# A change to a kernel

A Trainium2 kernel in Tile for eight cores. Each change is traced through the code before it is run; then its result is given, and at the end why.

## The inputs

From the reference program:

~~~python
kernel_name = 'mk_decoder_preln_d1_seqx_r4_60fcab'
~~~

The reference program's inputs, by name, type and shape, before any split over the cores:

~~~text
x: bfloat16 [2, 1024, 256]
ctx_768: bfloat16 [2, 77, 192]
L0_attn_Wq: bfloat16 [256, 256]
L0_attn_Wk: bfloat16 [256, 256]
L0_attn_Wv: bfloat16 [256, 256]
L0_attn_Wo: bfloat16 [256, 256]
L0_attn_last_k_init: bfloat16 [63, 16, 16]
L0_attn_last_v_init: bfloat16 [63, 16, 16]
L0_xattn_w_q: bfloat16 [256, 1024]
L0_xattn_w_k: bfloat16 [192, 1024]
L0_xattn_w_v: bfloat16 [192, 1024]
L0_xattn_w_out: bfloat16 [1024, 256]
L0_xattn_b_out: bfloat16 [256]
L0_ffn_shared_w1: bfloat16 [256, 1024]
L0_ffn_shared_b1: bfloat16 [1024]
L0_ffn_shared_w2: bfloat16 [1024, 256]
L0_ffn_shared_b2: bfloat16 [256]
L0_ffn_router_w: bfloat16 [256, 8]
L0_ffn_router_b: bfloat16 [8]
L0_ffn_exp_w1: bfloat16 [8, 256, 1024]
L0_ffn_exp_b1: bfloat16 [8, 1024]
L0_ffn_exp_w2: bfloat16 [8, 1024, 256]
L0_ffn_exp_b2: bfloat16 [8, 256]
~~~

## The kernel

This version passes the check below. Parts that the changes do not touch are left out, as marked.

~~~python
import concourse.bass as bass
import concourse.tile as tile
from concourse import mybir
from concourse.replica_groups import PhysicalAddress, get_dma_mask_from_physical, logical_to_physical_core_id
F32 = mybir.dt.float32
BF = mybir.dt.bfloat16
FP16 = mybir.dt.float16
I32 = mybir.dt.int32
U32 = mybir.dt.uint32
ET = mybir.EngineType
ACT = mybir.ActivationFunctionType
ALU = mybir.AluOpType
AX = mybir.AxisListType
PSUM = bass.MemoryType.PSUM
NEG = -1e30
def input_shard_spec():
    return {}
def kernel(tc, ins, outs):
    nc = tc.nc
    out = outs[0]
    x_d = ins["x"][:, :, :].flatten_outer_dims()
    with tc.tile_pool(name="cst", bufs=1) as cst, \
         tc.tile_pool(name="wk", bufs=1) as wk, \
         tc.tile_pool(name="rot", bufs=3) as rot:
        ab_cm = tc.tile_pool(name="ab", bufs=1)
        ab = ab_cm.__enter__()
        ones = cst.tile([128, 128], BF, name="ones")
        nc.vector.memset(ones[:], 1.0)
        psum_cm = tc.tile_pool(name="psum", bufs=8, space=PSUM)
        psum = psum_cm.__enter__()
        def bank(name="bk"):
            return psum.tile([128, 512], F32, tag="b", name=name)
        def bankh(name="bh"):
            return psum.tile([128, 1024], BF, tag="b", name=name)
        wrhs = ones[:, 0:1].to_broadcast([128, 512])
        def warm(n):
            wb = bank("wb")
            for _ in range(n):
                nc.tensor.matmul(wb[:], lhsT=ones[:], rhs=wrhs, start=True, stop=True, skip_group_check=True)
        wqkvo = {n: ab.tile([128, 2, 256], BF, name=f"ld{n}") for n in ("Wq", "Wk", "Wv", "Wo")}
        def load_w(eng, n):
            eng.dma_start(out=wqkvo[n][:], in_=ins[f"L0_attn_{n}"][:, :].rearrange("(t p) d -> p t d", p=128))
        load_w(nc.scalar, "Wq")
        load_w(nc.scalar, "Wk")
        kinit = ab.tile([64, 256], BF, name="kinit")
        vinit = ab.tile([128, 256], BF, name="vinit")
        nc.vector.memset(vinit[:], 0.0)
        pid = nc.sync.partition_id()
        xb = ab.tile([128, 2, 256], BF, name="xb")
        nc.sync.dma_start(out=xb[:], in_=x_d[bass.ds(pid * 256, 256), :].rearrange("(t p) d -> p t d", p=128))
        xh = ab.tile([64, 256], BF, name="xh")
# ... lines 52 to 56 left out
        ctx2 = ab.tile([77, 2, 192], BF, name="ctx2")
        nc.sync.dma_start(out=ctx2[:], in_=ins["ctx_768"][:, :, :].rearrange("b s c -> s b c"))
        wk2 = ab.tile([96, 2, 1024], BF, name="wk2")
        wv2 = ab.tile([96, 2, 1024], BF, name="wv2")
        nc.sync.dma_start(out=wk2[:], in_=ins["L0_xattn_w_k"][:, :].rearrange("(k p) o -> p k o", p=96))
        nc.sync.dma_start(out=wv2[:], in_=ins["L0_xattn_w_v"][:, :].rearrange("(k p) o -> p k o", p=96))
        wq2 = ab.tile([128, 2, 1024], BF, name="wq2")
        nc.sync.dma_start(out=wq2[:], in_=ins["L0_xattn_w_q"][:, :].rearrange("(k p) o -> p k o", p=128))
        wo2 = ab.tile([128, 8, 256], BF, name="wo2")
# ... lines 66 to 70 left out
        b1blk = cst.tile([128, 9, 128], BF, name="b1blk")
        b2e = cst.tile([128, 256], BF, name="b2e")
        ident = cst.tile([128, 128], BF, name="ident")
        mhalf = cst.tile([128, 3], F32, name="mhalf")
        shift = ab.tile([128, 128], BF, name="shift")
        maskT = ab.tile([128, 64], BF, name="maskT")
        kinit_p = ab.tile([128, 16, 32], BF, name="kinit_p")
        shf = ab.tile([128, 128], BF, name="shf")
        maskQ = ab.tile([128, 128], BF, name="maskQ")
        VA = ab.tile([128, 4, 16, 17], BF, name="VA")
# ... lines 81 to 93 left out
        fsel = cst.tile([128, 8], F32, name="fsel")
        bsel = cst.tile([128, 8], F32, name="bsel")
        mvA = ab.tile([128, 3, 2], F32, name="mvA")
        rsA = ab.tile([128, 3], F32, name="rsA")
# ... lines 98 to 105 left out
        for n in ("Wq", "Wk"):
            wT[n] = ab.tile([128, 2, 16, 32], BF, name=f"T{n}")
            nc.vector.memset(wT[n][:], 0.0)
        for n in ("Wv", "Wo"):
            wT[n] = ab.tile([128, 2, 256], BF, name=f"T{n}")
        flag = cst.tile([128, 1], F32, name="flag")
        nc.vector.tensor_copy(flag[:], fsel[:, bass.ds(pid_v, 1)])
        bfl = cst.tile([128, 1], F32, name="bfl")
        nc.vector.tensor_copy(bfl[:], bsel[:, bass.ds(pid_v, 1)])
        bigflag = cst.tile([128, 1], F32, name="bigflag")
        nc.vector.tensor_scalar(bigflag[:], flag[:], 1e30, None, op0=ALU.mult)
        nbfl = cst.tile([128, 1], F32, name="nbfl")
        nc.vector.tensor_scalar(nbfl[:], bfl[:], -1.0, 1.0, op0=ALU.mult, op1=ALU.add)
        nc.vector.tensor_scalar(shf[:], shift[:], flag[:], None, op0=ALU.mult)
        def ln_stats(mv, src, np_, name):
            st = rot.tile([128, 6], F32, tag="st", name=f"st_{name}")
            nc.vector.bn_stats(st[0:np_, :], src)
            nc.vector.bn_aggr(mv, st[0:np_, :])
        def ln_eps(rs, var):
            nc.vector.tensor_scalar(rs, var, 1e-5, None, op0=ALU.add)
        def ln_pow(rs):
            nc.gpsimd.tensor_tensor(rs, rs, mhalf[:, 0:1], ALU.pow)
        def ln_apply(dst, src, mu, rs):
            nc.vector.tensor_scalar(dst, src, mu, rs, op0=ALU.subtract, op1=ALU.mult)
        xn = ab.tile([128, 2, 256], BF, name="xn")
        xnh = ab.tile([128, 256], BF, name="xnh")
        nc.vector.memset(xnh[:], 0.0)
        xnT = ab.tile([128, 2, 320], BF, name="xnT")
        stA = [ab.tile([128, 6], F32, name=f"stA{i}") for i in range(3)]
# ... lines 135 to 139 left out
        ln_pow(rsA[:, 0:1])
        nc.vector.tensor_scalar(rsA[:, 1:2], mvA[:, 1, 1:2], 1e-5, bigflag[:], op0=ALU.add, op1=ALU.add)
        ln_pow(rsA[:, 1:2])
        nc.vector.bn_stats(stA[2][:], xb[:, 1, :])
# ... lines 144 to 151 left out
        def w_tr(n):
            pt = bankh(f"pt_{n}")
            for k in range(2):
                for o in range(2):
                    nc.tensor.transpose(pt[:, k * 256 + o * 128:k * 256 + o * 128 + 128],
                                        wqkvo[n][:, o, k * 128:(k + 1) * 128], ident[:])
            if n in ("Wq", "Wk"):
                src = pt[:, 0:512].rearrange("p (k h d) -> p k h d", k=2, d=16)
                if n == "Wq":
                    nc.scalar.activation(wT[n][:, :, :, 0:16], src, ACT.Copy, scale=0.25)
                else:
                    nc.scalar.copy(wT[n][:, :, :, 0:16], src)
            else:
                nc.scalar.copy(wT[n][:].rearrange("p a b -> p (a b)"), pt[:, 0:512])
        pt = bankh("pt_mask")
        for u in range(2):
            nc.tensor.transpose(pt[64 * u:64 * u + 64, 0:128], maskT[:], ident[:])
        nc.scalar.copy(maskQ[:], pt[:, 0:128])
        w_tr("Wq")
        w_tr("Wk")
        def x_tr(t):
            pt = bankh(f"pt_xn{t}")
            ptv = pt[:, 0:256].rearrange("p (k n) -> p k n", k=2)
            for k in range(2):
                nc.tensor.transpose(ptv[:, k, :], xn[:, t, k * 128:(k + 1) * 128], ident[:])
            nc.scalar.copy(xnT[:, :, 64 + 128 * t:192 + 128 * t], ptv)
        def x_trh():
            pt = bankh("pt_xnh")
            ptv = pt[:, 0:256].rearrange("p (k n) -> p k n", k=2)
            for k in range(2):
                nc.tensor.transpose(ptv[:, k, :], xnh[:, k * 128:(k + 1) * 128], ident[:])
            nc.vector.tensor_copy(xnT[:, :, 0:64], ptv[:, :, 0:64])
        QT = ab.tile([128, 4, 256], BF, name="QT")
        KT = ab.tile([128, 4, 320], BF, name="KT")
        V = {}
        def head_w(n, k, i):
            return wT[n][:, k, 4 * i:4 * i + 4, :].rearrange("p a b -> p (a b)")
        def a_q(t):
            pq = bank(f"pq{t}")
            for i in range(4):
                for k in range(2):
                    nc.tensor.matmul(pq[:, 128 * i:128 * i + 128], lhsT=head_w("Wq", k, i),
                                     rhs=xnT[:, k, 64 + 128 * t:192 + 128 * t], start=(k == 0), stop=(k == 1))
            nc.scalar.copy(QT[:, :, 128 * t:128 * t + 128], pq[:].rearrange("p (i n) -> p i n", i=4))
        def a_k(t):
            pk = bank(f"pk{t}")
            for i in range(4):
                for k in range(2):
                    nc.tensor.matmul(pk[:, 128 * i:128 * i + 128], lhsT=head_w("Wk", k, i),
                                     rhs=xnT[:, k, 64 + 128 * t:192 + 128 * t], start=(k == 0), stop=(k == 1))
            dst, src = KT[:, :, 64 + 128 * t:192 + 128 * t], pk[:].rearrange("p (i n) -> p i n", i=4)
            if t == 0:
                nc.vector.tensor_copy(dst, src)
            else:
                nc.scalar.copy(dst, src)
        def a_kh():
            pk = bank("pkh")
            for i in range(4):
                o = pk[:, 64 * i:64 * i + 64]
                for k in range(2):
                    nc.tensor.matmul(o, lhsT=head_w("Wk", k, i), rhs=xnT[:, k, 0:64], start=(k == 0), stop=(k == 1))
                nc.tensor.matmul(o, lhsT=kinit_p[:, 4 * i:4 * i + 4, :].rearrange("p a b -> p (a b)"),
                                 rhs=shf[:, 0:64], start=False, stop=True, skip_group_check=True)
            nc.scalar.copy(KT[:, :, 0:64], pk[:, 0:256].rearrange("p (i n) -> p i n", i=4))
        def a_v(c):
            pv = bank(f"pv{c}")
            for b in (2 * c, 2 * c + 1):
                o = pv[:, (b % 2) * 256:(b % 2) * 256 + 256]
                for k in range(2):
                    nc.tensor.matmul(o, lhsT=xnT[:, k, 64 * b:64 * b + 128], rhs=wT["Wv"][:, k, :],
                                     start=(k == 0), stop=(k == 1 and b > 0))
                if b == 0:
                    nc.tensor.matmul(o, lhsT=shf[:], rhs=vinit[:], start=False, stop=True)
            nc.scalar.copy(VA[:, 2 * c:2 * c + 2, :, 0:16], pv[:].rearrange("p (b h d) -> p b h d", b=2, d=16))
        maskQ4 = maskQ[:].unsqueeze(1).to_broadcast([128, 4, 128])
        maskT8 = maskT[:].unsqueeze(1).to_broadcast([128, 8, 64])
        def a_smask(t, rs=range(4)):
            V.setdefault(("s1", t), [])
            for r in rs:
                bk = bank(f"s1_{t}{r}")
                nc.tensor.matmul(bk[:], lhsT=ident[:], rhs=maskQ4, start=True, stop=True, skip_group_check=True)
                V["s1", t].append(bk)
        def a_scores(t):
            s1 = V["s1", t]
            for i in range(4):
                for u in range(2):
                    b = 2 * t + u
                    for r in range(4):
                        nc.tensor.matmul(s1[r][64 * u:64 * u + 64, 128 * i:128 * i + 128],
                                         lhsT=QT[32 * r:32 * r + 32, i, 64 * b:64 * b + 64],
                                         rhs=KT[32 * r:32 * r + 32, i, 64 * b:64 * b + 128],
                                         start=False, stop=True, skip_group_check=True)
        def a_max(t):
            s1 = V["s1", t]
            negm = ab.tile([128, 4, 4], BF, name=f"negm{t}")
            for r in range(4):
                nc.vector.tensor_reduce(out=negm[:, r, :], in_=s1[r][:].rearrange("p (i k) -> p i k", i=4), axis=AX.X,
                                        op=ALU.max, negate=True)
            V["negm", t] = negm
        def a_pmask(t, rs):
            for r in rs:
                bk = bank(f"s2_{t}{r}")
                nc.tensor.matmul(bk[:], lhsT=ident[:], rhs=maskT8, start=True, stop=True, skip_group_check=True)
                V["s2", t, r] = bk
        def a_probs(t):
            negm = V["negm", t]
            PT = ab.tile([128, 4, 4, 2, 64], BF, name=f"PT{t}")
            s2 = [V["s2", t, r] for r in range(4)]
            for r in range(4):
                for i in range(4):
                    nc.tensor.matmul(s2[r][:, 128 * i:128 * i + 128], lhsT=negm[:, r, i:i + 1].to_broadcast([128, 128]),
                                     rhs=ident[:], start=False, stop=True, skip_group_check=True)
            for i in range(4):
                for u in range(2):
# ... lines 266 to 272 left out
        def a_exp(t):
            for r in range(4):
                nc.scalar.activation(V["PT", t][:, r].rearrange("p i u q -> p (i u q)"), V["s2", t, r][:], ACT.Exp)
        def a_out(t):
            PT = V["PT", t]
            po = bank(f"po{t}")
            pov = po[:, 0:272].rearrange("p (h d) -> p h d", d=17)
            for r in range(4):
                for i in range(4):
                    h = 4 * i + r
                    for u in range(2):
                        nc.tensor.matmul(pov[64 * u:64 * u + 64, h, :], lhsT=PT[:, r, i, u, :], rhs=VA[:, 2 * t + u, h, :],
                                         start=True, stop=True, skip_group_check=True)
            V["pov", t] = pov
        def a_norm(t):
            pov = V["pov", t]
            rc = rot.tile([128, 16], F32, tag="rc", name=f"rc{t}")
            nc.vector.reciprocal(rc[:], pov[:, :, 16])
            ao = ab.tile([128, 16, 16], BF, name=f"ao{t}")
            nc.vector.tensor_tensor(ao[:], pov[:, :, 0:16], rc[:].unsqueeze(2).to_broadcast([128, 16, 16]), ALU.mult)
            V["ao", t] = ao
        def a_tr(t):
            ao = V["ao", t]
            pt = bankh(f"pt_ao{t}")
            aof = ao[:].rearrange("p h d -> p (h d)")
            for k in range(2):
                nc.tensor.transpose(pt[:, k * 128:(k + 1) * 128], aof[:, k * 128:(k + 1) * 128], ident[:])
            aoT = ab.tile([128, 2, 128], BF, name=f"aoT{t}")
            nc.vector.tensor_copy(aoT[:].rearrange("p a b -> p (a b)"), pt[:, 0:256])
            V["aoT", t] = aoT
        def a_res(t):
            py = bank(f"py{t}")
            nc.tensor.matmul(py[:, 0:256], lhsT=ident[:], rhs=xb[:, t, :], start=True, stop=False)
            V["x2", t] = py
        def a_proj(t):
            aoT, py = V["aoT", t], V["x2", t]
            for k in range(2):
                nc.tensor.matmul(py[:, 0:256], lhsT=aoT[:, k, :], rhs=wT["Wo"][:, k, :], start=False, stop=(k == 1))
        def a_keep(t):
            py = V["x2", t]
            x2b = ab.tile([128, 256], F32, name=f"x2b_{t}")
            nc.vector.tensor_tensor(x2b[:], py[:, 0:256], bo_bc[:], ALU.add)
            hi = ab.tile([128, 256], BF, name=f"x2hi_{t}")
            nc.gpsimd.tensor_copy(hi[:], x2b[:])
            lo = ab.tile([128, 256], BF, name=f"x2lo_{t}")
            nc.gpsimd.tensor_tensor(lo[:], x2b[:], hi[:], ALU.subtract)
            V["hl", t] = (hi, lo)
        def ln_s(t, src, tag):
            mv = rot.tile([128, 2], F32, tag="mv", name=f"mv_{tag}{t}")
            rs = rot.tile([128, 1], F32, tag="rs", name=f"rs_{tag}{t}")
            ln_stats(mv[:], src, 128, f"{tag}{t}")
            ln_eps(rs[:], mv[:, 1:2])
            ln_pow(rs[:])
            V["ln", t] = (src, mv, rs)
        def ln_p(t, tag):
            src, mv, rs = V["ln", t]
            xn_ = (wk if tag == "c" else ab).tile([128, 256], BF, name=f"xn{tag}_{t}")
            ln_apply(xn_[:], src, mv[:, 0:1], rs[:])
            V["xn" + tag, t] = xn_
        def ln_b(t, dstT, tag):
            xn_ = V["xn" + tag, t]
            pt = bankh(f"pt_xn{tag}{t}")
            for k in range(2):
                nc.tensor.transpose(pt[:, k * 128:(k + 1) * 128], xn_[:, k * 128:(k + 1) * 128], ident[:])
            nc.scalar.copy(dstT[:, :, 128 * t:128 * t + 128], pt[:, 0:256].rearrange("p (k n) -> p k n", k=2))
        xn2T = ab.tile([128, 2, 256], BF, name="xn2T")
        xn3T = wk.tile([128, 2, 256], BF, name="xn3T")
        ctxs = ab.tile([77, 192], BF, name="ctxs")
        ctxT = ab.tile([96, 2, 128], BF, name="ctxT")
        KT2 = ab.tile([128, 8, 128], BF, name="KT2")
        VA2 = ab.tile([77, 16, 65], BF, name="VA2")
        def ctx_sel():
            nc.gpsimd.memset(ctxT[:], 0.0)
            nc.gpsimd.memset(VA2[:, :, 64:65], 1.0)
            nc.gpsimd.tensor_scalar(ctxs[:], ctx2[:, 0, :], nbfl[0:77, :], None, op0=ALU.mult)
            nc.vector.scalar_tensor_tensor(ctxs[:], ctx2[:, 1, :], bfl[0:77, :], ctxs[:], op0=ALU.mult, op1=ALU.add)
        def ctx_tr():
            pt = bankh("pt_ctx")
            for k in range(2):
                nc.tensor.transpose(pt[0:96, k * 128:k * 128 + 77], ctxs[:, k * 96:(k + 1) * 96], ident[0:77, 0:77])
            nc.scalar.copy(ctxT[:, :, 0:77], pt[0:96, 0:256].rearrange("p (k n) -> p k n", k=2)[:, :, 0:77])
        def ctx_k(jj):
            pk = bank(f"pk2_{jj}")
            for j4 in range(4):
                j = jj * 4 + j4
                for k in range(2):
                    nc.tensor.matmul(pk[:, j4 * 128:(j4 + 1) * 128], lhsT=wk2[:, k, j * 128:(j + 1) * 128], rhs=ctxT[:, k, :],
                                     start=(k == 0), stop=(k == 1))
            nc.scalar.copy(KT2[:, jj * 4:(jj + 1) * 4, :].rearrange("p a b -> p (a b)"), pk[:])
        def ctx_v(jj):
            pv = bank(f"pv2_{jj}")
            for k in range(2):
                nc.tensor.matmul(pv[0:77, :], lhsT=ctxT[:, k, 0:77], rhs=wv2[:, k, jj * 512:(jj + 1) * 512],
                                 start=(k == 0), stop=(k == 1))
            nc.scalar.copy(VA2[:, jj * 8:(jj + 1) * 8, 0:64], pv[0:77, :].rearrange("p (h d) -> p h d", d=64))
        lstrict = cst.tile([128, 128], BF, name="lstrict")
        pat = cst.tile([128, 8, 256], BF, name="pat")
        iota = cst.tile([128, 512], FP16, name="iota")
        iota1 = cst.tile([128, 256], FP16, name="iota1")
        iota8 = cst.tile([128, 8], F32, name="iota8")
        ones8 = cst.tile([128, 8], F32, name="ones8")
        def route_consts():
            nc.gpsimd.affine_select(out=lstrict[:], in_=ones[:], pattern=[[1, 128]], compare_op=ALU.is_gt,
                                    fill=0.0, base=0, channel_multiplier=-1)
            nc.gpsimd.memset(pat[:], 1.0)
            nc.gpsimd.affine_select(out=pat[:], in_=pat[:], pattern=[[-1, 8], [0, 256]], compare_op=ALU.is_equal,
                                    fill=0.0, base=0, channel_multiplier=1)
            nc.gpsimd.iota(iota1[:], pattern=[[1, 256]], base=1, channel_multiplier=0, allow_small_or_imprecise_dtypes=True)
            nc.gpsimd.iota(iota[:], pattern=[[1, 512]], base=1, channel_multiplier=0, allow_small_or_imprecise_dtypes=True)
            nc.gpsimd.iota(iota8[:], pattern=[[1, 8]], base=0, channel_multiplier=0, allow_small_or_imprecise_dtypes=True)
            nc.gpsimd.memset(ones8[:], 1.0)
            nc.gpsimd.memset(euler[:], 2.718281828459045)
        def b_q(t):
            QT2 = ab.tile([128, 8, 128], BF, name=f"QT2_{t}")
            for jj in range(2):
                pq = bank(f"pq2_{t}{jj}")
                for j4 in range(4):
                    j = jj * 4 + j4
                    for k in range(2):
                        nc.tensor.matmul(pq[:, j4 * 128:(j4 + 1) * 128], lhsT=wq2[:, k, j * 128:(j + 1) * 128],
                                         rhs=xn2T[:, k, 128 * t:128 * t + 128], start=(k == 0), stop=(k == 1))
                dst = QT2[:, jj * 4:(jj + 1) * 4, :].rearrange("p a b -> p (a b)")
                if jj == 0 or t == 0:
                    nc.scalar.activation(dst, pq[:], ACT.Copy, scale=0.125)
                else:
                    nc.vector.tensor_scalar(dst, pq[:], 0.125, None, op0=ALU.mult)
            V["QT2", t] = QT2
        def b_scores(t):
            QT2 = V["QT2", t]
            negm = ab.tile([128, 2, 8], BF, name=f"negmx{t}")
# ... lines 403 to 414 left out
        def b_probs(t, jj):
            QT2, negm = V["QT2", t], V["negmx", t]
            if jj == 0:
                V["P2", t] = ab.tile([77, 2, 8, 128], BF, name=f"P2_{t}")
            P2 = V["P2", t]
            for jj in (jj,):
                s2 = [bank(f"x2_{t}{jj}{r}") for r in range(2)]
                for r in range(2):
                    for j4 in range(4):
                        j = jj * 4 + j4
                        nc.tensor.matmul(s2[r][:, j4 * 128:(j4 + 1) * 128], lhsT=negm[:, r, j:j + 1].to_broadcast([128, 128]),
                                         rhs=ident[:], start=(j4 == 0), stop=True, skip_group_check=True)
                for j4 in range(4):
                    j = jj * 4 + j4
# ... lines 429 to 431 left out
                V["x2s", t, jj] = s2
        def b_exp(t, jj, r):
            nc.scalar.activation(V["P2", t][:, r, jj * 4:jj * 4 + 4, :].rearrange("p a b -> p (a b)"),
                                 V["x2s", t, jj][r][0:77, :], ACT.Exp)
        def b_out(t, g):
            P2 = V["P2", t]
            if g == 0:
                V["ao2", t] = ab.tile([128, 16, 64], BF, name=f"ao2_{t}")
                V["ao2T", t] = ab.tile([128, 8, 128], BF, name=f"ao2T_{t}")
            rc2 = ab.tile([128, 4], F32, name=f"rc2_{t}{g}")
            po = bank(f"po2_{t}{g}")
            pov = po[:, 0:260].rearrange("p (h d) -> p h d", d=65)
            for hh in range(4):
                h = 4 * g + hh
                nc.tensor.matmul(pov[:, hh, :], lhsT=P2[:, h % 2, h // 2, :], rhs=VA2[:, h, :], start=True, stop=True,
                                 skip_group_check=True)
            V["po2", t, g] = (pov, rc2)
        def b_norm2(t, gs):
            for g in gs:
                pov, rc2 = V["po2", t, g]
                nc.vector.reciprocal(rc2[:], pov[:, :, 64])
            for g in gs:
                pov, rc2 = V["po2", t, g]
                nc.vector.tensor_tensor(V["ao2", t][:, 4 * g:4 * g + 4, :], pov[:, :, 0:64],
                                        rc2[:].unsqueeze(2).to_broadcast([128, 4, 64]), ALU.mult)
        def b_tr(t, g):
            ao2, ao2T = V["ao2", t], V["ao2T", t]
            ao2f = ao2[:].rearrange("p h d -> p (h d)")
            pt = bankh(f"pt_ao2{t}{g}")
            for j in range(4):
                nc.tensor.transpose(pt[:, j * 128:(j + 1) * 128], ao2f[:, (4 * g + j) * 128:(4 * g + j + 1) * 128], ident[:])
            V["pt2", t, g] = pt
        def b_ev(t, g, eng):
            dst = V["ao2T", t][:, 4 * g:4 * g + 4, :].rearrange("p a b -> p (a b)")
            (nc.scalar.copy if eng == "a" else nc.vector.tensor_copy)(dst, V["pt2", t, g][:, 0:512])
        def b_res(t):
            hi, lo = V["hl", t]
            py = bank(f"py2_{t}")
            nc.tensor.matmul(py[:, 0:256], lhsT=ident[:], rhs=hi[:], start=True, stop=False)
            nc.tensor.matmul(py[:, 0:256], lhsT=ident[:], rhs=lo[:], start=False, stop=False)
            V["x3", t] = py
        def b_proj(t, g):
            ao2T, py = V["ao2T", t], V["x3", t]
            for j in range(4 * g, 4 * g + 4):
                nc.tensor.matmul(py[:, 0:256], lhsT=ao2T[:, j, :], rhs=wo2[:, j, :], start=False, stop=(j == 7))
        acc = [None, None]
        acc_hl = [wk.tile([128, 256], BF, name=f"acc_{n}") for n in ("hi", "lo")]
        def acc_split():
            nc.gpsimd.tensor_copy(acc_hl[0][:], acc[1][:])
            nc.gpsimd.tensor_tensor(acc_hl[1][:], acc[1][:], acc_hl[0][:], ALU.subtract)
        def b_keep(t):
            acc[t] = wk.tile([128, 256], F32, name=f"acc{t}")
            nc.vector.tensor_tensor(acc[t][:], V["x3", t][:, 0:256], sb2_bc[:], ALU.add)
        M = wk.tile([128, 2, 8], BF, name="M")
        O = wk.tile([128, 2, 2, 8], F32, name="O")
        comb = wk.tile([128, 2, 128], BF, name="comb")
        nc.gpsimd.memset(comb[:], 0.0)
        wsel = wk.tile([128, 2, 2], F32, name="wsel")
        def router(t):
            pr = bank(f"pr{t}")
            for k in range(2):
                nc.tensor.matmul(pr[:, 0:8], lhsT=xn3T[:, k, 128 * t:128 * t + 128], rhs=rw[:, k, :], start=(k == 0), stop=(k == 1))
            V["pr", t] = pr
        lgt = wk.tile([128, 2, 8], F32, name="lgt")
        m8t = wk.tile([128, 2, 8], F32, name="m8t")
        ixt = wk.tile([128, 2, 8], U32, name="ixt")
        ixf = wk.tile([128, 2, 2], F32, name="ixf")
        lgm = wk.tile([128, 2, 9], F32, name="lgm")
        pw = wk.tile([128, 2, 9], F32, name="pw")
        euler = cst.tile([128, 18], F32, name="euler")
        def router_max(t):
            nc.vector.tensor_tensor(lgt[:, t, :], V["pr", t][:, 0:8], rb_bc[:], ALU.add)
            nc.vector.max(m8t[:, t, :], lgt[:, t, :])
        def router_idx(t):
            nc.vector.max_index(ixt[:, t, :], m8t[:, t, :], lgt[:, t, :])
            nc.vector.tensor_copy(ixf[:, t, :], ixt[:, t, 0:2])
        def router_sel(t):
            for a in range(2):
                nc.vector.tensor_scalar(O[:, t, a, :], iota8[:], ixf[:, t, a:a + 1], None, op0=ALU.is_equal)
            nc.vector.tensor_tensor(M[:, t, :], O[:, t, 0, :], O[:, t, 1, :], ALU.add)
        def router_exp(t):
            nc.vector.tensor_scalar(lgm[:, t, 0:8], lgt[:, t, :], m8t[:, t, 0:1], None, op0=ALU.subtract)
            nc.vector.tensor_scalar(lgm[:, t, 8:9], m8t[:, t, 1:2], m8t[:, t, 0:1], None, op0=ALU.subtract)
            nc.gpsimd.tensor_tensor(pw[:, t, :], euler[:, 0:9], lgm[:, t, :], ALU.pow)
        def router_w():
            zz = wk.tile([128, 2], F32, name="zz")
            dn = wk.tile([128, 2], F32, name="dn")
            nc.vector.tensor_reduce(out=zz[:], in_=pw[:, :, 0:8], axis=AX.X, op=ALU.add)
            e2 = pw[:, :, 8]
            nc.vector.scalar_tensor_tensor(dn[:], zz[:], 1e-9, e2, op0=ALU.mult, op1=ALU.add)
            nc.vector.tensor_scalar(dn[:], dn[:], 1.0, None, op0=ALU.add)
            nc.vector.reciprocal(wsel[:, :, 0], dn[:])
            nc.vector.tensor_tensor(wsel[:, :, 1], wsel[:, :, 0], e2, ALU.mult)
            for t in range(2):
                ctmp = rot.tile([128, 8], F32, tag="ctmp", name=f"ctmp{t}")
                nc.vector.tensor_scalar(ctmp[:], O[:, t, 0, :], wsel[:, t, 0:1], None, op0=ALU.mult)
                nc.vector.scalar_tensor_tensor(comb[:, t, 0:8], O[:, t, 1, :], wsel[:, t, 1:2], ctmp[:], op0=ALU.mult, op1=ALU.add)
        def bcast_row(name, src, n):
            t = cst.tile([128, n], BF, name=name)
            nc.sync.dma_start(out=t[:], in_=src.partition_broadcast(128))
            return t
        bo_bc = bcast_row("bo_bc", ins["L0_xattn_b_out"][:], 256)
        sb2_bc = bcast_row("sb2_bc", ins["L0_ffn_shared_b2"][:], 256)
        rb_bc = bcast_row("rb_bc", ins["L0_ffn_router_b"][:], 8)
        rw = cst.tile([128, 2, 8], BF, name="rw")
        nc.sync.dma_start(out=rw[:], in_=ins["L0_ffn_router_w"][:, :].rearrange("(k p) e -> p k e", p=128))
        nc.sync.dma_start(out=b1blk[0:8, 0:8, :], in_=ins["L0_ffn_exp_b1"][:, :].rearrange("e (t p) -> t e p", p=128))
        nc.sync.dma_start(out=b1blk[0:8, 8, :], in_=ins["L0_ffn_shared_b1"][:].rearrange("(t p) -> t p", p=128))
        nc.sync.dma_start(out=b2e[0:8, :], in_=ins["L0_ffn_exp_b2"][:, :])
        sw1 = cst.tile([128, 2, 1024], BF, name="sw1")
        sw2 = cst.tile([128, 8, 256], BF, name="sw2")
        nc.sync.dma_start(out=sw1[:], in_=ins["L0_ffn_shared_w1"][:, :].rearrange("(k p) f -> p k f", p=128))
        nc.sync.dma_start(out=sw2[:], in_=ins["L0_ffn_shared_w2"][:, :].rearrange("(k p) f -> p k f", p=128))
        ew1, ew2 = [], []
        for e in range(8):
            a = cst.tile([128, 2, 1024], BF, name=f"ew1_{e}")
            b = cst.tile([128, 8, 256], BF, name=f"ew2_{e}")
            nc.sync.dma_start(out=a[:], in_=ins["L0_ffn_exp_w1"][e, :, :].rearrange("(k p) f -> p k f", p=128))
            nc.sync.dma_start(out=b[:], in_=ins["L0_ffn_exp_w2"][e, :, :].rearrange("(k p) f -> p k f", p=128))
            ew1.append(a)
            ew2.append(b)
        b1T = wk.tile([128, 9, 8], F32, name="b1T")
        gw = wk.tile([128, 1], F32, name="gw")
        def gelu_warm():
            nc.scalar.activation(gw[:], mhalf[:, 0:1], ACT.Gelu)
        def b1_tr():
            pt = bank("pt_b1")
            for e in range(9):
                nc.tensor.matmul(pt[:, 8 * e:8 * e + 8], lhsT=b1blk[:, e, :], rhs=ident[:, 0:8], start=True, stop=True,
                                 skip_group_check=True)
            nc.vector.tensor_copy(b1T[:].rearrange("p e f -> p (e f)"), pt[:, 0:72])
# ... lines 563 to 676 left out
        router_exp(1)
        manual_cm.__exit__(None, None, None)
        psum_cm.__exit__(None, None, None)
        ab_cm.__exit__(None, None, None)
        fw_cm = tc.tile_pool(name="fw", bufs=1, reuse_waits="tile")
        fw = fw_cm.__enter__()
        ps_h_cm = tc.tile_pool(name="ps_h", bufs=4, space=PSUM, reuse_waits="tile")
        ps_h = ps_h_cm.__enter__()
        ps_a_cm = tc.tile_pool(name="ps_a", bufs=1, space=PSUM, reuse_waits="tile")
        ps_a = ps_a_cm.__enter__()
        ps_g_cm = tc.tile_pool(name="ps_g", bufs=2, space=PSUM, reuse_waits="tile")
        ps_g = ps_g_cm.__enter__()
        pacc = ps_a.tile([128, 2, 256], F32, name="pacc")
        py = ps_a.tile([128, 2, 256], F32, name="py")
        mine = fw.tile([128, 512], BF, name="mine")
        yT = fw.tile([128, 2, 768], BF, name="yT")
        PS = fw.tile([128, 2, 2, 512], BF, name="PS")
        PSs = fw.tile([128, 2, 512], BF, name="PSs")
        cntf = fw.tile([128, 8], F32, name="cntf")
        basef = fw.tile([128, 16], F32, name="basef")
        nc.gpsimd.memset(basef[:], 0.0)
        regs = fw.tile([1, 16], I32, name="regs")
        G = [fw.tile([128, 2, 256], BF, name=f"G{g}") for g in range(2)]
        cT = fw.tile([128, 256], BF, name="cT")
        hbs = [fw.tile([128, 2, 256], F32, name=f"hb{i}") for i in range(2)]
        with tc.manual_schedule(engines={ET.PE, ET.Activation, ET.DVE}):
            pe, ac, dv = nc.tensor, nc.scalar, nc.vector
            one = {ET.PE: pe.to_reg(1), ET.Activation: ac.to_reg(1), ET.DVE: dv.to_reg(1)}
            c256, c2 = ac.to_reg(256), ac.to_reg(2)
            p256, p2 = pe.to_reg(256), pe.to_reg(2)
            hS = fw.tile([128, 8, 256], BF, name="hS")
            def shared1(pc):
                ph = ps_h.tile([128, 2, 256], F32, tag="h", name=f"phS{pc}")
                for j in range(2):
                    f = 2 * pc + j
                    for k in range(2):
                        pe.matmul(ph[:, j, :], lhsT=sw1[:, k, f * 128:(f + 1) * 128], rhs=xn3T[:, k, :],
                                  start=(k == 0), stop=(k == 1))
                V["phS", pc] = ph
            def gelu_s(pc, js=range(2)):
                for j in js:
                    f = 2 * pc + j
                    ac.activation(hS[:, f, :], V["phS", pc][:, j, :], ACT.Gelu, bias=b1T[:, 8, f:f + 1])
            for pc in range(3):
                shared1(pc)
                gelu_s(pc)
            misc = ps_g.tile([128, 2, 256], F32, tag="g", name="misc")[:].rearrange("p a b -> p (a b)")
            pe.matmul(misc[:, 0:8], lhsT=lstrict[:], rhs=M[:, 0, :], start=True, stop=True, skip_group_check=True)
            pe.matmul(misc[:, 8:16], lhsT=ones[:], rhs=M[:, 0, :], start=False, stop=True, skip_group_check=True)
            pe.matmul(misc[:, 8:16], lhsT=lstrict[:], rhs=M[:, 1, :], start=False, stop=True, skip_group_check=True)
            for t in range(2):
                pe.matmul(misc[:, 16:24], lhsT=ones[:], rhs=M[:, t, :], start=False, stop=True, skip_group_check=True)
            shared1(3)
            dv.tensor_scalar(regs[:, 0:8], misc[0:1, 16:24], 1.0, None, op0=ALU.max)
            q = fw.tile([128, 2, 8], F32, name="q")
            PE_ = [fw.tile([128, 2, 256], BF, name=f"PE{e}") for e in range(8)]
            for t in range(2):
                dv.scalar_tensor_tensor(q[:, t, :], misc[:, 8 * t:8 * t + 8], 1.0, M[:, t, :], op0=ALU.add, op1=ALU.mult)
            def onehot(eng, e):
                for t in range(2):
                    eng.tensor_scalar(PE_[e][:, t, :], iota1[:], q[:, t, e:e + 1], None, op0=ALU.is_equal)
            onehot(dv, 0)
            dv.tensor_copy(cntf[:], misc[:, 16:24])
            onehot(dv, 1)
            dv.tensor_tensor_scan(basef[:, 1:9], ones8[:], cntf[:], 0.0, op0=ALU.mult, op1=ALU.add)
            onehot(dv, 2)
            dv.tensor_copy(regs[:, 8:16], basef[0:1, 0:8])
            for e in range(3, 6):
                onehot(dv, e)
            for e in range(6, 8):
                onehot(nc.gpsimd, e)
            acc_split()
            def shared2(fs):
                for f in fs:
                    for t in range(2):
                        pe.matmul(pacc[:, t, :], lhsT=hS[:, f, 128 * t:128 * t + 128], rhs=sw2[:, f, :],
                                  start=(t == 0 and f == 0), stop=True, skip_group_check=True)
            shared2(range(0, 4))
            kw = dict(skip_runtime_bounds_check_because="counts of 256 tokens that each pick two experts")
            val = {}
            def load(et, h, lo=0):
                _, vs = nc.values_load_multi_w_load_instructions(regs[0:1, lo + 4 * h:lo + 4 * h + 4], engines=[et],
                                                                 min_val=0 if lo else 1, max_val=512 if lo else 256, **kw)
                for j in range(4):
                    val[et, lo, 4 * h + j] = vs[j]
            def shapes(eng, et, h, lo, d1):
                o = one[et]
                eng.move_shape([eng.shape_register(lo + 4 * h + j) for j in range(4)],
                               [[(o, val[et, 0, 4 * h + j]), d1 or (o, o), (o, o), (o, o)] for j in range(4)])
            for h in range(2):
                load(ET.PE, h)
            for h in range(2):
                shapes(pe, ET.PE, h, 0, None)
                shapes(pe, ET.PE, h, 8, (p256, p2))
            for h in range(2):
                load(ET.Activation, h)
                shapes(ac, ET.Activation, h, 0, (c256, c2))
            for h in range(2):
                shapes(ac, ET.Activation, h, 8, None)
            ss = fw.tile([128, 2, 2], F32, name="ss")
            sp = fw.tile([128, 2, 8], F32, name="sp")
            def slots():
                router_w()
                for t in range(2):
                    dv.tensor_tensor(sp[:, t, :], q[:, t, :], basef[:, 0:8], ALU.add)
                for t in range(2):
                    for a in range(2):
                        junk = rot.tile([128, 8], F32, tag="junk", name=f"junk{t}{a}")
                        dv.scalar_tensor_tensor(junk[:], O[:, t, a, :], 1.0, sp[:, t, :], op0=ALU.mult, op1=ALU.mult,
                                                accum_out=ss[:, t, a:a + 1])
            def slots_hot(t):
                for a in range(2):
                    dv.tensor_scalar(PS[:, t, a, :], iota[:], ss[:, t, a:a + 1], wsel[:, t, a:a + 1],
                                     op0=ALU.is_equal, op1=ALU.mult)
                dv.tensor_tensor(PSs[:, t, :], PS[:, t, 0, :], PS[:, t, 1, :], ALU.add)
            for h in range(2):
                load(ET.DVE, h, 8)
            for h in range(2):
                load(ET.DVE, h)
                shapes(dv, ET.DVE, h, 0, None)
            dv.memset(py[:], 0.0)
            slots()
            hTs = {}
            xg = {}
            def gather(e):
                r1 = pe.shape_register(e)
                pg = ps_g.tile([128, 2, 256], F32, tag="g", name=f"pg{e}")
                for d in range(2):
                    for t in range(2):
                        pe.matmul(pg[:, d, :].shape_from_register(r1), lhsT=V["xnc", t][:, d * 128:(d + 1) * 128],
                                  rhs=PE_[e][:, t, :].shape_from_register(r1), start=(d == 0 and t == 0), stop=True,
                                  skip_group_check=True)
                xg[e] = rot.tile([128, 2, 256], BF, tag="xg", name=f"xg{e}")
                rb = ac.shape_register(e)
                ac.activation(xg[e][:].shape_from_register(rb), pg[:].shape_from_register(rb), ACT.Copy)
            def mm1(e):
                r1, r2 = pe.shape_register(e), pe.shape_register(8 + e)
                ra, ra1, rv = ac.shape_register(e), ac.shape_register(8 + e), dv.shape_register(e)
                hT = rot.tile([128, 8, 256], BF, tag="hT", name=f"hT{e}")
                hTs[e] = hT
                hb = hbs[e % 2]
                for pc in range(4):
                    how = "p"
                    ph = ps_h.tile([128, 2, 256], F32, tag="h", name=f"ph{e}_{pc}")
                    if how == "p":
                        pe.matmul(ph[:].shape_from_register(r2), lhsT=b1blk[:, e, :],
                                  rhs=pat[:, 2 * pc:2 * pc + 2, :].shape_from_register(r2), start=True, stop=True,
                                  skip_group_check=True)
                    fs = (2 * pc, 2 * pc + 1)
                    for j, f in enumerate(fs):
                        for k in range(2):
                            pe.matmul(ph[:, j, :].shape_from_register(r1), lhsT=ew1[e][:, k, f * 128:(f + 1) * 128],
                                      rhs=xg[e][:, k, :].shape_from_register(r1), start=(k == 0 and how != "p"), stop=True,
                                      skip_group_check=True)
                    if how == "a":
                        for j, f in enumerate(fs):
                            ac.activation(hT[:, f, :].shape_from_register(ra1), ph[:, j, :].shape_from_register(ra1), ACT.Gelu,
                                          bias=b1T[:, e, f:f + 1])
                        continue
                    src = ph
                    if how == "v":
                        src = hb
                        for j, f in enumerate(fs):
                            dv.tensor_scalar(hb[:, j, :].shape_from_register(rv), ph[:, j, :].shape_from_register(rv),
                                             b1T[:, e, f:f + 1], None, op0=ALU.add)
                    ac.activation(hT[:, 2 * pc:2 * pc + 2, :].shape_from_register(ra), src[:].shape_from_register(ra), ACT.Gelu)
            def mm2(e, dst, d):
                r1 = pe.shape_register(e)
                for f in range(8):
                    pe.matmul(dst.shape_from_register(r1), lhsT=ew2[e][:, f, d * 128:(d + 1) * 128],
                              rhs=hTs[e][:, f, :].shape_from_register(r1), start=(f == 0), stop=True,
                              skip_group_check=True)
            def keep(eng, e, src, d=slice(0, 2)):
                et = ET.DVE if eng is dv else ET.Activation
                (dv.tensor_copy if eng is dv else ac.copy)(yT[:, d, bass.ds(val[et, 8, e], 256)], src)
            def combine(g):
                pG = ps_h.tile([128, 2, 256], F32, tag="h", name=f"pG{g}")
                for s_ in range(2):
                    st = 2 * g + s_
                    for t in range(2):
                        pe.matmul(pG[:, s_, 128 * t:128 * t + 128], lhsT=PSs[:, t, st * 128:(st + 1) * 128],
                                  rhs=ident[:], start=(s_ == 0 and t == 0), stop=True, skip_group_check=True)
                ac.copy(G[g][:], pG[:])
            def bias2():
                miscT = ps_h.tile([128, 2, 256], BF, tag="h", name="miscT")
                for t in range(2):
                    pe.transpose(miscT[:, 0, 128 * t:128 * t + 128], comb[:, t, :], ident[:])
                dv.tensor_copy(cT[:], miscT[:, 0, :])
            gelu_s(3, (0,))
            gather(0)
            gelu_s(3, (1,))
            gather(1)
            mm1(0)
            for h in range(2):
                load(ET.Activation, h, 8)
            shared2(range(4, 8))
            for e in range(1, 8):
                if e < 7:
                    gather(e + 1)
                    mm1(e)
                if e == 4:
                    bias2()
                if e == 7:
                    combine(0)
                    combine(1)
                for d in range(2):
                    mm2(e - 1, py[:, d, :], d)
                keep(ac if e in (1, 2) else dv, e - 1, py[:])
                if e < 3:
                    slots_hot(e - 1)
                if e == 6:
                    acc2 = fw.tile([128, 256], F32, name="acc2")
                    for t in range(2):
                        pe.matmul(pacc[:, t, :], lhsT=cT[:, 128 * t:128 * t + 128], rhs=b2e[:], start=False, stop=True,
                                  skip_group_check=True)
                    for i in range(2):
                        pe.matmul(pacc[:, 1, :], lhsT=ident[:], rhs=acc_hl[i][:], start=False, stop=True, skip_group_check=True)
                    dv.tensor_tensor(acc2[:], pacc[:, 0, :], acc[0][:], ALU.add)
            mm1(7)
            ysl = [fw.tile([128, 256], BF, name=f"ysl{st}") for st in range(4)]
            pf = ps_h.tile([128, 256], F32, tag="h", name="pf")
            def slot_tr(st):
                pt = ps_g.tile([128, 256], BF, tag="g", name=f"ptr{st}")
                for d in range(2):
                    pe.transpose(pt[:, d * 128:(d + 1) * 128], yT[:, d, st * 128:(st + 1) * 128], ident[:])
                (ac.copy if st == 3 else dv.tensor_copy)(ysl[st][:], pt[:])
            def scatter(st, t):
                pe.matmul((pf[:], pacc[:, 1, :])[t], lhsT=G[st // 2][:, st % 2, 128 * t:128 * t + 128], rhs=ysl[st][:],
                          start=(st == 0 and t == 0), stop=True, skip_group_check=True)
            slot_tr(0)
            slot_tr(1)
            for d in range(2):
                mm2(7, py[:, d, :], d)
                keep((dv, ac)[d], 7, py[:, d, :], d)
            for t in range(2):
                scatter(0, t)
            slot_tr(2)
            slot_tr(3)
            for t in range(2):
                scatter(1, t)
            for st in range(2, 4):
                for t in range(2):
                    scatter(st, t)
            dv.tensor_tensor(mine[:, 0:256], pf[:], acc2[:], ALU.add)
            ac.copy(mine[:, 256:512], pacc[:, 1, :])
        ps_g_cm.__exit__(None, None, None)
        ps_a_cm.__exit__(None, None, None)
        ps_h_cm.__exit__(None, None, None)
        every = fw.tile([128, 8, 512], BF, name="every")
        o = out[:, :, :].flatten_outer_dims()
        groups = [(1, 4), (4, 6), (6, 8)]
        with tc.collective(replica_groups=[list(range(8))], shared_outs=[every[:]], sems=3) as cc:
            for arm in tc.SwitchCoreId([ET.Pool, ET.SP], n=128):
                rank = arm.logical % 8
                phys = [logical_to_physical_core_id(arm.logical - rank + r, arm.node_id_4) for r in range(8)]
                mask = [get_dma_mask_from_physical(p, phys[0]) if r else 0 for r, p in enumerate(phys)]
                if rank:
                    pa = PhysicalAddress.from_phys(phys[0], node_id=arm.node_id_4)
                    (sem,) = [cc.sems[i] for i, (a, b) in enumerate(groups) if a <= rank < b]
                    for t in range(2):
                        h = slice(256 * t, 256 * t + 256)
                        cc.remote_dma(every[:, rank, h], mine[:, h], remote_sem=sem, pid=pa.pnc, routing_id=pa.rid,
                                      dma_engine_mask=mask[rank])
                else:
                    nc.sync.dma_start(out=o[0:256, :].rearrange("(t p) d -> p t d", p=128),
                                      in_=mine[:].rearrange("p (t d) -> p t d", d=256))
                    cc.wait_entry_barrier(synchronizes=[every[:]])
                    for sem, (a, b) in zip(cc.sems, groups):
                        cc.wait_inc(sem, 2 * sum(bin(m).count("1") for m in mask[a:b]), acquire=[every[:, a:b, :]])
                        nc.sync.dma_start(out=o[256 * a:256 * b, :].rearrange("(r t p) d -> p (r t) d", r=b - a, p=128),
                                          in_=every[:, a:b, :].rearrange("p r (t d) -> p (r t) d", d=256))
        fw_cm.__exit__(None, None, None)
~~~

## The check

Each version is built for the chip and then run in the instruction-level simulator with its race detector on. The run must end, and the outputs must be finite and agree with the reference within bounds. A version can fail by a data race, a semaphore race, a deadlock, NaN or inf, wrong values, a read of memory that it has not written, or a refusal by the build. The simulator fills memory that was never written with NaN and refuses most reads of bytes that still belong to an earlier tile. Tile gives a tile its slot at its first write; tiles of one tag take their slots in the order in which the code first writes them, while other ready work may be reordered; a deadlock over slots is found when the kernel is built.

## Change 1, to the kernel above

~~~diff
--- before.py
+++ after.py
@@ -474,6 +474,8 @@
             ao2T, py = V["ao2T", t], V["x3", t]
             for j in range(4 * g, 4 * g + 4):
                 nc.tensor.matmul(py[:, 0:256], lhsT=ao2T[:, j, :], rhs=wo2[:, j, :], start=False, stop=(j == 7))
+        zer = wk.tile([128, 256], BF, name="zer")
+        nc.gpsimd.memset(zer[:], 0.0)
         acc = [None, None]
         acc_hl = [wk.tile([128, 256], BF, name=f"acc_{n}") for n in ("hi", "lo")]
         def acc_split():
@@ -894,20 +896,24 @@
                     dv.tensor_tensor(acc2[:], pacc[:, 0, :], acc[0][:], ALU.add)
             mm1(7)
             ysl = [fw.tile([128, 256], BF, name=f"ysl{st}") for st in range(4)]
-            pf = ps_h.tile([128, 256], F32, tag="h", name="pf")
             def slot_tr(st):
                 pt = ps_g.tile([128, 256], BF, tag="g", name=f"ptr{st}")
                 for d in range(2):
                     pe.transpose(pt[:, d * 128:(d + 1) * 128], yT[:, d, st * 128:(st + 1) * 128], ident[:])
                 (ac.copy if st == 3 else dv.tensor_copy)(ysl[st][:], pt[:])
+            V["pf"] = None
             def scatter(st, t):
-                pe.matmul((pf[:], pacc[:, 1, :])[t], lhsT=G[st // 2][:, st % 2, 128 * t:128 * t + 128], rhs=ysl[st][:],
+                if V["pf"] is None:
+                    V["pf"] = ps_h.tile([128, 256], F32, tag="h", name="pf")
+                pe.matmul((V["pf"][:], pacc[:, 1, :])[t], lhsT=G[st // 2][:, st % 2, 128 * t:128 * t + 128], rhs=ysl[st][:],
                           start=(st == 0 and t == 0), stop=True, skip_group_check=True)
+            p7 = ps_h.tile([128, 256], F32, tag="h", name="p7")
+            pe.matmul(p7[:], lhsT=ident[:], rhs=zer[:], start=True, stop=True)
             slot_tr(0)
             slot_tr(1)
-            for d in range(2):
-                mm2(7, py[:, d, :], d)
-                keep((dv, ac)[d], 7, py[:, d, :], d)
+            for d, dst in enumerate((p7[:], py[:, 1, :])):
+                mm2(7, dst, d)
+                keep((dv, ac)[d], 7, dst, d)
             for t in range(2):
                 scatter(0, t)
             slot_tr(2)
@@ -917,32 +923,30 @@
             for st in range(2, 4):
                 for t in range(2):
                     scatter(st, t)
-            dv.tensor_tensor(mine[:, 0:256], pf[:], acc2[:], ALU.add)
+            dv.tensor_tensor(mine[:, 0:256], V["pf"][:], acc2[:], ALU.add)
             ac.copy(mine[:, 256:512], pacc[:, 1, :])
         ps_g_cm.__exit__(None, None, None)
         ps_a_cm.__exit__(None, None, None)
         ps_h_cm.__exit__(None, None, None)
         every = fw.tile([128, 8, 512], BF, name="every")
         o = out[:, :, :].flatten_outer_dims()
-        groups = [(1, 4), (4, 6), (6, 8)]
-        with tc.collective(replica_groups=[list(range(8))], shared_outs=[every[:]], sems=3) as cc:
-            for arm in tc.SwitchCoreId([ET.Pool, ET.SP], n=128):
+        groups = [(1, 2), (4, 6), (2, 4), (6, 8)]
+        with tc.collective(replica_groups=[list(range(8))], shared_outs=[every[:]], sems=4) as cc:
+            for arm in tc.SwitchCoreId([ET.Pool, ET.SP, ET.Activation], n=128):
                 rank = arm.logical % 8
                 phys = [logical_to_physical_core_id(arm.logical - rank + r, arm.node_id_4) for r in range(8)]
                 mask = [get_dma_mask_from_physical(p, phys[0]) if r else 0 for r, p in enumerate(phys)]
                 if rank:
                     pa = PhysicalAddress.from_phys(phys[0], node_id=arm.node_id_4)
                     (sem,) = [cc.sems[i] for i, (a, b) in enumerate(groups) if a <= rank < b]
-                    for t in range(2):
-                        h = slice(256 * t, 256 * t + 256)
-                        cc.remote_dma(every[:, rank, h], mine[:, h], remote_sem=sem, pid=pa.pnc, routing_id=pa.rid,
-                                      dma_engine_mask=mask[rank])
+                    cc.remote_dma(every[:, rank, :], mine[:], remote_sem=sem, pid=pa.pnc, routing_id=pa.rid,
+                                  dma_engine_mask=mask[rank])
                 else:
                     nc.sync.dma_start(out=o[0:256, :].rearrange("(t p) d -> p t d", p=128),
                                       in_=mine[:].rearrange("p (t d) -> p t d", d=256))
                     cc.wait_entry_barrier(synchronizes=[every[:]])
                     for sem, (a, b) in zip(cc.sems, groups):
-                        cc.wait_inc(sem, 2 * sum(bin(m).count("1") for m in mask[a:b]), acquire=[every[:, a:b, :]])
-                        nc.sync.dma_start(out=o[256 * a:256 * b, :].rearrange("(r t p) d -> p (r t) d", r=b - a, p=128),
+                        cc.wait_inc(sem, sum(bin(m).count("1") for m in mask[a:b]), acquire=[every[:, a:b, :]])
+                        (nc.sync if a < 4 else nc.scalar).dma_start(out=o[256 * a:256 * b, :].rearrange("(r t p) d -> p (r t) d", r=b - a, p=128),
                                           in_=every[:, a:b, :].rearrange("p r (t d) -> p (r t) d", d=256))
         fw_cm.__exit__(None, None, None)
~~~

### Trace

1. Hunks in order.
 - `zer`: a new `wk` tile, [128,256] BF, 512 bytes per partition, cleared by `nc.gpsimd.memset`.
 - `pf`: its `tile()` call moves into the first `scatter` and is kept in `V["pf"]`, still tag "h" of `ps_h`.
 - `p7`: a new [128,256] F32 tile of tag "h", filled by a matmul of `ident` with `zer`.
 - Last expert: `mm2`/`keep` use `p7[:]` for d=0 and `py[:, 1, :]` for d=1.
 - Final add: it reads `V["pf"]`.
 - Collective: four groups and four semaphores, `ET.Activation` in the switch, one remote DMA per sender instead of two, the factor 2 gone from the wait, and the output DMAs split between sync and scalar.

2. `zer`. The writer is Pool into SBUF, which is legal. The only reader is `pe.matmul(p7[:], lhsT=ident[:], rhs=zer[:], ...)`. Both operands are BF, with 128 contraction rows, 128 output partitions and 256 columns, so the output takes 1 KiB of a bank. `wk` is opened at the top and outlives `ab`, so these bytes are not handed on when `ab` closes. Tile orders PE behind the memset. Growth is 512 bytes, too small for a sum.

3. PSUM banks in the last section: `ps_h` 4, `ps_a` 2 (`pacc`, `py`), `ps_g` 2, which makes 8. `p7` adds a tile of an existing tag and no bank.

4. Slots of tag "h". First writes near the end, in code order: `pG0`, `pG1` (e==7), `ph7_0` to `ph7_3` (`mm1(7)`), `p7`, `pf`. With four slots, at `p7` the four `ph7_*` may all be live. Can `p7` wait for something behind it? It needs `ph7_0` released, whose last reader is the Gelu in `mm1(7)`. ACT reaches that Gelu after the two `ac.copy(G[g][:], pG[:])`, which need only PE work issued earlier. The Gelu itself needs only matmuls ahead of `p7` on PE. No cycle.
 `pf` then needs `ph7_1`, freed by the second Gelu, or any other freed slot. `scatter(0,0)` comes after both `mm2(7, ...)` calls, so the first-write order is `p7` then `pf`. This closes without a cycle.

5. What `p7` holds. Take expert 7 with 70 tokens, so r1 gives 70 columns. The zero matmul has `start=True` and writes all 256 columns with 0. `mm2(7, p7[:], 0)` at f=0 has `start=True`: the Trainium skill's PSUM page says this clears the bits of the whole bank but not the data, and overwrites the addressed columns. Thus columns 0..69 take the product and 70..255 keep 0. Trips f=1..7 find the bits set on 0..69 and add. `keep(dv, 7, p7[:], 0)` reads 256 columns, all written. Without the zero matmul, columns 70..255 would have come from an old Gelu input, so `zer` closes the question of stale bytes.

6. `py[:, 1, :]` for d=1. Columns beyond the count hold older finite values, starting from `dv.memset(py[:], 0.0)`. The f=0 `start=True` clears the bits of the whole `py` bank, but nobody accumulates into `py[:, 0, :]` any more. The DVE `keep` of e==7 in the loop (expert 6) reads `py[:]`, and the new write into `py[:, 1, :]` overlaps it, so Tile makes PE wait. DVE reading `p7` while PE writes `py` touches different banks, so no PSUM collision arises.

7. Where the tails land in `yT`. `basef` gives base7 = 512 − count7, with 256 ≤ base7 ≤ 512. Columns from base7+70 = 512 up lie outside what `slot_tr` reads, since st=3 ends at 512. The largest address is 512+256 = 768, the width of `yT`. `slot_tr(0)` and `slot_tr(1)` read columns 0..255 before `keep` of expert 7, which starts at 256 or later. Their order in the code is unchanged. `keep` uses `val[DVE,8,7]` and `val[Activation,8,7]`, both loaded by `load(ET.DVE, h, 8)` and `load(ET.Activation, h, 8)`.

8. `scatter`. First trip (0,0): `V["pf"]` is None, so the tile is made and written with `start=True`. Trip (0,1): the tuple still names `V["pf"][:]`, index 1 picks `pacc[:, 1, :]`, and start is False. Trips (1,0), (2,0) and (3,0) accumulate into the same `pf`. The final `dv.tensor_tensor` reads one PSUM operand, `V["pf"][:]`, and SBUF `acc2`, which is legal. `pf` and `p7` sit in separate slots or follow one another after release.

9. Sender side. Ranks map as 1→sem0, 2 and 3→sem2, 4 and 5→sem1, 6 and 7→sem3. Each rank is in exactly one group, so the one-element unpacking succeeds. The DMA moves `mine[:]` [128,512] into `every[:, rank, :]` [128,512], 1024 bytes a partition. It reads both halves, so it waits for both the DVE add and `ac.copy(mine[:, 256:512], ...)`.

10. Counts. The earlier wait was 2·Σ popcount for two DMAs per sender, so one DMA gives popcount increments. One DMA and `sum(bin(m).count("1") ...)` agree. With, say, two engines in every mask, sem0 expects 2 and the other three expect 4. Every wait needs its total, so no partial set of landings can satisfy a two-rank group. The spread over engines does not change with the row length.

11. Receiver. Could a DMA on ACT read `every` ahead of the wait? `cc.wait_inc(..., acquire=[every[:, a:b, :]])` registers the range that the DMA reads, so Tile orders it, whatever queue issues it. ACT is now in the `SwitchCoreId` list, so its instructions inside an arm have a branch. The Trainium skill's DMA page counts ACT among the HWDGE issuers, so the plain copy is legal there. The wait order 1, 4–5, 2–3, 6–7 cannot block: senders do not depend on rank 0's progress beyond the entry barrier.

12. Shapes. For (1,2): `o[256:512]` with r=1 gives p × 2 × 256, against `every[:, 1:2, :]` as p × 2 × 256. For (6,8): `o[1536:2048]` gives p × 4 × 256 on both sides. The groups plus the rank 0 store cover rows 0..2047 once, so no DRAM writes overlap.

13. `a_probs`, `b_probs` and `b_scores` are partly left out; nothing here touches them.

14. Weighing: every new buffer has a writer before its reader, and the semaphore totals match. The riskiest new access is the scalar-queue read of `every[:, 4:6, :]`; the `acquire=` of its wait together with the added `ET.Activation` closes it. Next is `p7`'s tail, closed by the `zer` matmul. The forecast is a pass, with some doubt left for how the switch treats a third engine.

Verdict before the run: it passes the check (chance of passing: 87 in 100).

### Result

The version passed the check.

## Why change 1 passed

A near version read memory that it had not written, or went out of bounds:

~~~text
concourse.bass_interp.WorkerFailure: Worker process crashed during simulation: 1 (exit code 1), 2 (exit code 1), 3 (exit code 1), 4 (exit code 1), 5 (exit code 1), 6 (exit code 1), 7 (exit code 1), 8 (exit code 1)
Worker 1 raised RuntimeError: Attempt to read data for psum tensor p7_1864 (id: 141) accessed memory that's potentially conflicting with
- phS0_1207 (line 709, id: 90)
- ph6_2_1756 (line 820, id: 130)
~~~

From that version to this one:

~~~diff
--- before.py
+++ after.py
@@ -475,4 +475,6 @@
             for j in range(4 * g, 4 * g + 4):
                 nc.tensor.matmul(py[:, 0:256], lhsT=ao2T[:, j, :], rhs=wo2[:, j, :], start=False, stop=(j == 7))
+        zer = wk.tile([128, 256], BF, name="zer")
+        nc.gpsimd.memset(zer[:], 0.0)
         acc = [None, None]
         acc_hl = [wk.tile([128, 256], BF, name=f"acc_{n}") for n in ("hi", "lo")]
@@ -895,5 +897,4 @@
             mm1(7)
             ysl = [fw.tile([128, 256], BF, name=f"ysl{st}") for st in range(4)]
-            pf = ps_h.tile([128, 256], F32, tag="h", name="pf")
             def slot_tr(st):
                 pt = ps_g.tile([128, 256], BF, tag="g", name=f"ptr{st}")
@@ -901,10 +902,14 @@
                     pe.transpose(pt[:, d * 128:(d + 1) * 128], yT[:, d, st * 128:(st + 1) * 128], ident[:])
                 (ac.copy if st == 3 else dv.tensor_copy)(ysl[st][:], pt[:])
+            V["pf"] = None
             def scatter(st, t):
-                pe.matmul((pf[:], pacc[:, 1, :])[t], lhsT=G[st // 2][:, st % 2, 128 * t:128 * t + 128], rhs=ysl[st][:],
+                if V["pf"] is None:
+                    V["pf"] = ps_h.tile([128, 256], F32, tag="h", name="pf")
+                pe.matmul((V["pf"][:], pacc[:, 1, :])[t], lhsT=G[st // 2][:, st % 2, 128 * t:128 * t + 128], rhs=ysl[st][:],
                           start=(st == 0 and t == 0), stop=True, skip_group_check=True)
+            p7 = ps_h.tile([128, 256], F32, tag="h", name="p7")
+            pe.matmul(p7[:], lhsT=ident[:], rhs=zer[:], start=True, stop=True)
             slot_tr(0)
             slot_tr(1)
-            p7 = ps_h.tile([128, 256], F32, tag="h", name="p7")
             for d, dst in enumerate((p7[:], py[:, 1, :])):
                 mm2(7, dst, d)
@@ -919,5 +924,5 @@
                 for t in range(2):
                     scatter(st, t)
-            dv.tensor_tensor(mine[:, 0:256], pf[:], acc2[:], ALU.add)
+            dv.tensor_tensor(mine[:, 0:256], V["pf"][:], acc2[:], ALU.add)
             ac.copy(mine[:, 256:512], pacc[:, 1, :])
         ps_g_cm.__exit__(None, None, None)
~~~

The change could most easily have broken at `keep((dv, ac)[d], 7, dst, d)` with `p7[:]`. It reads all 256 columns, while `mm2(7, dst, d)` writes only as many columns as the count held in `pe.shape_register(e)`.

What keeps it right is `pe.matmul(p7[:], lhsT=ident[:], rhs=zer[:], start=True, stop=True)`, which writes the whole tile first. `mm2` then clears the bank's bits at f=0 but, by the Trainium skill's PSUM page, no data, so the tail stays 0.

The near version lacked that matmul and `zer`. Its `p7` was first written by the partial-width `mm2`, so the read of `p7` met bytes still belonging to `phS0` and `ph6_2`, earlier tiles of tag "h"; the message names all three. The rule is the check's: most reads of bytes that still belong to an earlier tile are refused.

The same edit moves the `pf` call into `scatter`, but a slot is given at first write, and `scatter` follows `mm2(7, ...)` in both versions; that move is likely inert.

In the collective, one DMA per sender matches the total without the factor 2, and `acquire=[every[:, a:b, :]]` holds the later read of those rows on either queue, although `wait_inc` itself executes nothing.

The trace in hindsight. The forecast was right. Step 5 decided it: the tail columns of `p7` and the full-width matmul that fills them. Steps 9 and 10 settle the sender and its counts.

Step 4 holds on slots: `mm1(7)` runs after the loop, its order "First writes near the end, in code order: `pG0`, `pG1` (e==7), `ph7_0` to `ph7_3`" recounts correctly, and four slots then hold `ph7_0` to `ph7_3`. 

Step 11 rests on `acquire=`, and rightly: `wait_inc` holds no engine by default, and this core's later reads and writes of the range named there wait for the count. The pass settles the doubt about `ET.Activation` as a third engine in the switch, for the simulator only; no run on a chip is shown.

To carry over. When a full-width read is moved to a fresh PSUM tile whose matmuls write a register-sized width, check that some instruction writes every column of that tile first, since the old tile's one-time clear does not carry over.
